# A change to a kernel

A Trainium2 kernel in Tile. Each change is traced through the code before it is run; then its result is given, and at the end why.

## The inputs

From the reference program:

~~~python
kernel_name = 'mk_adj_seq_d4_adj_128_81ed70'
~~~

The reference program's inputs, by name, type and shape:

~~~text
x: float32 [16, 1024, 128]
adj: int32 [1024, 1024]
L0_gnn_Wq: float32 [128, 128]
L0_gnn_Wk: float32 [128, 128]
L0_gnn_Wv: float32 [128, 128]
L0_gnn_Wo: float32 [128, 128]
L0_gnn_bo: float32 [128]
L0_gnn_ln1_g: float32 [128]
L0_gnn_ln1_b: float32 [128]
L0_gnn_W1: float32 [128, 256]
L0_gnn_b1: float32 [256]
L0_gnn_W2: float32 [256, 128]
L0_gnn_b2: float32 [128]
L0_gnn_ln2_g: float32 [128]
L0_gnn_ln2_b: float32 [128]
L1_gnn_W: float32 [128, 128]
L1_gnn_a_src: float32 [128]
L1_gnn_a_dst: float32 [128]
L1_gnn_ln_gamma: float32 [128]
L1_gnn_ln_beta: float32 [128]
L2_gnn_Wq: float32 [128, 128]
L2_gnn_Wk: float32 [128, 128]
L2_gnn_Wv: float32 [128, 128]
L2_gnn_Wo: float32 [128, 128]
L2_gnn_bo: float32 [128]
L2_gnn_ln1_g: float32 [128]
L2_gnn_ln1_b: float32 [128]
L2_gnn_W1: float32 [128, 256]
L2_gnn_b1: float32 [256]
L2_gnn_W2: float32 [256, 128]
L2_gnn_b2: float32 [128]
L2_gnn_ln2_g: float32 [128]
L2_gnn_ln2_b: float32 [128]
L3_gnn_Wq: float32 [128, 128]
L3_gnn_Wk: float32 [128, 128]
L3_gnn_Wv: float32 [128, 128]
L3_gnn_Wo: float32 [128, 128]
L3_gnn_bo: float32 [128]
L3_gnn_ln1_g: float32 [128]
L3_gnn_ln1_b: float32 [128]
L3_gnn_W1: float32 [128, 256]
L3_gnn_b1: float32 [256]
L3_gnn_W2: float32 [256, 128]
L3_gnn_b2: float32 [128]
L3_gnn_ln2_g: float32 [128]
L3_gnn_ln2_b: float32 [128]
~~~

## The kernel

This version passes the check below. Parts that the changes do not touch are left out, as marked.

~~~python
from contextlib import ExitStack
from itertools import islice
import numpy as np
import concourse.bacc as bacc
import concourse.bass as bass
import concourse.tile as tile
from concourse import mybir
from concourse._compat import with_exitstack
from concourse.hw_specs import get_activation_tables
from concourse.bass_utils import run_bass_kernel_spmd
from concourse.masks import make_identity
F32 = mybir.dt.float32
BF16 = mybir.dt.bfloat16
I32 = mybir.dt.int32
AF = mybir.ActivationFunctionType
ALU = mybir.AluOpType
PSUM = bass.MemoryType.PSUM
DRAM = bass.MemoryType.DRAM
P = 128
D = 128
H = 8
HD = 16
FF = 256
F = FF // P
EPS = 1e-5
SLOPE = 0.2
NEG = -(2.0**100)
FLOOR = -(2.0**99)
TINY = 1e-30
ATTN = ("Wq", "Wk", "Wv", "Wo", "bo", "ln1_g", "ln1_b", "W1", "b1", "W2", "b2", "ln2_g", "ln2_b")
GAT = ("W", "a_src", "a_dst", "ln_gamma", "ln_beta")
LAYERS = (("L0", ATTN), ("L1", GAT), ("L2", ATTN), ("L3", ATTN))
B = 16
N = 1024
T = N // P
GR = 2
G = B // GR
HF = 2
GH = G // HF
ROW = G * D
S = 4
J = P // 32
ROWS = (
# ... lines 44 to 48 left out
CAPS = (
# ... lines 50 to 52 left out
TOP = max(map(max, CAPS))
QUADS = TOP // S
MIX = J
def row_of(t, j):
    return ROWS[j][t]
SORTED_CAPS = [0] * (T * J)
MOVES = [0] * (T * J)
# ... lines 60 to 63 left out
COUNT = [[c // S for c in _caps] for _caps in CAPS]
QUARTERS = []
for _t in range(T):
    _q = [(_j, _s) for _j in range(J) for _s in range(S * COUNT[_t][_j], CAPS[_t][_j])]
    _first = _q[0][0]
    QUARTERS.append(_q + [(_first, S * COUNT[_t][_first] + _s) for _s in range(len(_q), S)])
assert all(len(_q) == S for _q in QUARTERS)
SHARED = [sorted({j for j, _ in _q}) for _q in QUARTERS]
PIECES = []
for _t in range(T):
    _c = [(_j, _r) for _r in range(QUADS) for _j in (0, 2, 1, 3) if COUNT[_t][_j] > _r]
    PIECES.append([sorted(_c[_k : _k + 2]) for _k in range(0, len(_c), 2)])
    PIECES[_t].insert(3, [(MIX, 0)])
PLACE = {
    (_t, *_c): _n for _t in range(T) for _n, _c in enumerate(sum(PIECES[_t], []))
}
MOST = max(sum(map(len, _pieces)) for _pieces in PIECES)
MARK = {}
for _t in range(T):
    for _j in range(J):
        for _r in range(COUNT[_t][_j]):
            MARK[_t, _j, _r] = len(MARK)
    for _j in SHARED[_t]:
        MARK[_t, MIX, _j] = len(MARK)
def of_piece(v, piece):
    a, b = piece[0][0], piece[-1][0]
    if len(piece) == 2 and a == b:
        return v[:, a : a + 1].to_broadcast([v.shape[0], 2, v.shape[2]])
    return v[:, a : b + 1 : max(b - a, 1)]
STEPS = 13
GRAPH_STEPS = 7
LATE = (1, 1, 2, 2)
EDGES = 4
AHEAD = 4
LIMIT = 1e25
BOTH = list(get_activation_tables("gen3")).index("natural_log_exp_and_others")
def rows_of(v, n=P):
    return bass.AP(tensor=v.tensor, offset=v.offset, ap=[[0, n], [1, v.shape[0]]])
@with_exitstack
def sparse_path(ctx: ExitStack, tc: tile.TileContext, a: dict, out: bass.AP, flag):
    nc = tc.nc
    const = ctx.enter_context(tc.tile_pool(name="const", bufs=1))
    dram = ctx.enter_context(tc.tile_pool(name="dram", bufs=1, space=DRAM))
    banks = ctx.enter_context(tc.tile_pool(name="banks", bufs=4, space=PSUM))
    ybanks = ctx.enter_context(tc.tile_pool(name="ybanks", bufs=2, space=PSUM))
    accs = ctx.enter_context(tc.tile_pool(name="accs", bufs=1, space=PSUM))
    def bank(shape):
        return banks.tile(shape, F32, tag="ps", name="ps")
    ident = const.tile([P, P], F32, name="ident")
    make_identity(nc, ident)
    centre = const.tile([P, P], F32, name="centre")
    nc.vector.tensor_scalar(centre, ident, 1.0 / D, None, ALU.subtract)
    rep = const.tile([P, J, S, 32], F32, name="rep")
# ... lines 117 to 122 left out
    def rep_of(j, whole=False):
        q = slice(0, P) if whole else slice(32 * j, 32 * j + 32)
        return rep[q, j].rearrange("p s n -> p (s n)")
# ... lines 126 to 131 left out
    root = const.tile([P, 1], F32, name="root")
    nc.vector.memset(root, (EPS / D) ** 0.5)
    idx = const.tile([P, 2, T, J, QUADS], I32, name="idx")
    marks = const.tile([P, len(MARK), 32], F32, name="marks")
    nc.gpsimd.memset(marks, 0.0)
    places = const.tile([P, GR, T], I32, name="places")
    halves = const.tile([P, HF], I32, name="halves")
    bad = const.tile([P, T], F32, name="bad")
    seen = const.tile([P, 2, G * H], F32, name="seen")
    nc.gpsimd.memset(seen, 0.0)
    wts = ctx.enter_context(tc.tile_pool(name="wts", bufs=2))
    states = ctx.enter_context(tc.tile_pool(name="states", bufs=2))
    inputs = ctx.enter_context(tc.tile_pool(name="inputs", bufs=4))
    gathers = ctx.enter_context(tc.tile_pool(name="gathers", bufs=EDGES))
    reps = ctx.enter_context(tc.tile_pool(name="reps", bufs=2))
    ones_ = ctx.enter_context(tc.tile_pool(name="ones_", bufs=1))
    twos = ctx.enter_context(tc.tile_pool(name="twos", bufs=2))
    exps = ctx.enter_context(tc.tile_pool(name="exps", bufs=2))
    scratch = ctx.enter_context(ExitStack())
    s1 = scratch.enter_context(tc.tile_pool(name="s1", bufs=1))
    s3 = scratch.enter_context(tc.tile_pool(name="s3", bufs=3))
    def gather_buffer():
        return gathers.tile([P, max(4 * ROW, J * (ROW + G))], F32, tag="e", name="e")
    little = const.tile([P, T * TOP + 32 + 4 * J * QUADS], F32, name="little")
    at = [0]
    def some(*shape, dtype=F32):
        n = at[0]
        at[0] += int(np.prod(shape))
        t = little[:, n : at[0]]
        t = t if dtype == F32 else t.bitcast(dtype)
        return t.rearrange("p (j k) -> p j k", k=shape[-1])
# ... lines 163 to 165 left out
    def fetch_edges(fetch):
        edges = s3.tile([P, N], I32, tag="edges", name="edges")
        fetch(edges)
        return edges
    def graph(wide):
        def by_columns(t):
            return fetch_edges(
                lambda e: nc.sync.dma_start(e, a["adj"][t * P : (t + 1) * P, :])
            )
# ... lines 175 to 182 left out
        cols_i = s1.tile([P, 2, T], I32, name="cols_i")
# ... lines 184 to 188 left out
        caps = s1.tile([P, T + T * J], F32, name="caps")
        cols = s1.tile([P, 2, T], F32, name="cols")
        nid = s1.tile([P, T], F32, name="nid")
        three = s1.tile([P, T, 3], BF16, name="three")
        deg = s1.tile([P, T], F32, name="deg")
        for t in range(T):
# ... lines 195 to 197 left out
            if t + 3 < T:
                ahead.append(by_columns(t + 3))
            if t == 4:
                nc.sync.dma_start(caps, a["caps"])
# ... lines 202 to 219 left out
        def over_partitions(col):
            ps = bank([T, P])
            nc.tensor.transpose(ps, col, ident)
            turn = s1.tile([T, P], F32, tag="turn", name="turn")
            nc.vector.tensor_copy(turn, ps)
            dst = accs.tile([P, HF, GH * D], F32, tag="acc", name="acc")
            dst = dst.rearrange("p h d -> p (h d)")
            for t in range(T):
                nc.tensor.matmul(
                    dst[:, t * P : (t + 1) * P], sel[:, t, :], turn, start=True, stop=True
                )
            return dst
        key = s1.tile([P, T], F32, name="key")
        nc.vector.scalar_tensor_tensor(key, deg, float(N), nid, ALU.mult, ALU.subtract)
        keys = over_partitions(key)
        rank = s1.tile([P, T], F32, name="rank")
# ... lines 236 to 241 left out
        rank_i = s1.tile([P, T], I32, name="rank_i")
        ranks = s1.tile([P, T], F32, name="ranks")
# ... lines 244 to 258 left out
        where = s1.tile([P, T], F32, name="where")
        nc.vector.tensor_reduce(where, which, mybir.AxisListType.X, ALU.add)
        nc.vector.tensor_tensor(where, where, rank, ALU.add)
        pack = s1.tile([P, T], F32, name="pack")
        nc.vector.tensor_scalar(pack, nid, -1.0, float(2 * N * N + N), ALU.mult, ALU.add)
        nc.vector.scalar_tensor_tensor(pack, where, -2.0 * N, pack, ALU.mult, ALU.add)
        perm = s1.tile([P, T, N], BF16, name="perm")
        ids = bank([P, T, 3])
        for t in range(T):
            nc.vector.tensor_scalar(perm[:, t, :], iota, rank[:, t : t + 1], None, ALU.is_equal)
            for q in range(T):
                if t == 0 and q == 0:
                    zeros = lists[:, 0, :].bitcast(BF16)[:, : T * 3]
                    nc.tensor.matmul(
# ... lines 273 to 275 left out
                nc.tensor.matmul(
                    ids[:, q, :], perm[:, t, q * P : (q + 1) * P], three[:, t, :],
                    start=False, stop=(t == T - 1 and q == T - 1),
                )
            if t == 0:
# ... lines 281 to 283 left out
        node = s1.tile([P, T], F32, name="node")
        sorted_ = s1.tile([P, T, 3], F32, name="sorted")
# ... lines 286 to 289 left out
        node_i = s1.tile([P, T], I32, name="node_i")
        nc.vector.tensor_copy(node_i, node)
        ahead = []
        def by_position(q):
            return fetch_edges(lambda e: nc.gpsimd.indirect_dma_start(
                out=e, out_offset=None, in_=a["adj"][:, :],
                in_offset=bass.IndirectOffsetOnAxis(ap=node_i[:, q : q + 1], axis=0),
            ))
        order = sorted({row_of(0, j) for j in range(J)})
        order += [q for q in range(T) if q not in order]
        ahead = [by_position(q) for q in order[:3]]
        there = s1.tile([P, T], F32, name="there")
# ... lines 302 to 315 left out
        low = s1.tile([P, T], F32, name="low")
# ... lines 317 to 320 left out
        for at, q in enumerate(order):
            v = vs[:, :N]
            nc.vector.scalar_tensor_tensor(v, ahead[at], 0.0, values, ALU.not_equal, ALU.mult)
            if at + 3 < T:
                ahead.append(by_position(order[at + 3]))
            top = -(-max(SORTED_CAPS[q * J : (q + 1) * J]) // 8) * 8
            for k in range(0, top, 8):
                nc.vector.max(lists[:, q, k : k + 8], v)
                if k + 8 < top:
                    last, v = v, vs[:, N:] if k % 16 == 0 else vs[:, :N]
                    nc.vector.match_replace(v, lists[:, q, k : k + 8], last, 0.0)
                yield 1
            if 0 < at < 5:
                yield ("load", "spread", "queries", "slots")[at - 1]
    def slots():
        def spread(q):
            ps = bank([P, J, TOP])
            for j in range(J):
                nc.tensor.matmul(
                    ps[:, j, :], rep_of(j, True), lists[:, row_of(q, j), :],
                    start=True, stop=True,
                )
            return ps
# ... lines 344 to 362 left out
            def flat(v):
                return v.rearrange("p j k -> p (j k)")
# ... lines 365 to 391 left out
    def centred(t, width):
        m = wts.tile([P, width // D], F32, tag=f"mean{width // D}", name="mean")
        rows = t.rearrange("p (f d) -> p f d", d=D)
        nc.vector.tensor_reduce(m, rows, mybir.AxisListType.X, ALU.add)
        nc.vector.tensor_scalar(m, m, 1.0 / D, None, ALU.mult)
        nc.vector.tensor_tensor(
            rows, rows, m.rearrange("p (f o) -> p f o", o=1).to_broadcast([P, width // D, D]),
            ALU.subtract,
        )
    def load_weights(layer):
        t = wts.tile([P, 2 * D], F32, tag="Wkv", name="Wkv")
# ... lines 403 to 406 left out
        for name in ATTN:
            src = a[f"{layer}_gnn_{name}"]
            if name in ("Wq", "Wo", "W1"):
                t = wts.tile([P, src.shape[1]], F32, tag=name, name=name)
                nc.sync.dma_start(t, src)
            elif name == "W2":
                t = wts.tile([P, F, D], F32, tag=name, name=name)
                nc.sync.dma_start(t, src.rearrange("(f p) d -> p f d", p=P))
            elif name == "b1":
                t = wts.tile([P, F], F32, tag=name, name=name)
                with nc.allow_non_contiguous_dma(reason="a bias, once"):
                    nc.sync.dma_start(t, src.rearrange("(f p) -> p f", p=P))
            elif name.startswith("ln") or name in ("b2", "bo"):
                t = wts.tile([P, 1], F32, tag=name, name=name)
                nc.sync.dma_start(t, src.rearrange("(p o) -> p o", o=1))
            else:
                continue
            w[layer, name] = t
        yield
# ... lines 426 to 436 left out
    wg = const.tile([P, D + 2], F32, name="wg")
    def load_graph_weights():
        for name in GAT[3:]:
            t = const.tile([P, 1], F32, name=name)
# ... lines 441 to 443 left out
        ends = const.tile([P, 2], F32, name="ends")
# ... lines 445 to 452 left out
        wgT = wts.tile([P, P], F32, tag="Wo", name="wgT")
# ... lines 454 to 460 left out
    for l, (_, names) in enumerate(LAYERS):
        for g in range(GR):
            width = 2 * ROW if names is ATTN else ROW + G
            tables[l, g] = dram.tile([N, width], F32, name=f"table{l}{g}")
    kept = {
        (l, g): dram.tile([T, P, HF, GH * P], F32, name=f"kept{l}{g}")
        for l in range(1, len(LAYERS)) for g in range(GR)
    }
    xs = {}
    srcs = {}
    def project(l, g, t, h, x, kv=None):
# ... lines 472 to 474 left out
        if LAYERS[l][1] is ATTN:
            if kv is None:
                kv = twos.tile([P, 2, GH, D], F32, tag="kv", name="kv")
# ... lines 478 to 494 left out
        kv = twos.tile([P, GH * D + GH], F32, tag="kv", name="kv")
        if h == 0:
            srcs[g, t] = const.tile([P, G], F32, name=f"src{g}{t}")
# ... lines 498 to 507 left out
            )
            at = h * GH + i
            nc.scalar.copy(
                srcs[g, t][:, at : at + 2].rearrange("p (g o) -> p g o", o=1), ps[:, :, D + 1 :]
            )
            yield
        nc.sync.dma_start(table[:, h * GH * D : (h + 1) * GH * D], kv[:, : GH * D])
        nc.sync.dma_start(table[:, ROW + h * GH : ROW + (h + 1) * GH], kv[:, GH * D :])
    def normed(y, dve=False):
        z = twos.tile([P, GH, D], F32, tag="o", name="z")
        total = smalls.tile([P, GH], F32, tag="total", name="total")
        if dve:
            nc.vector.tensor_copy(z, y)
            nc.vector.tensor_tensor(z, z, y, ALU.mult)
            nc.vector.tensor_reduce(total, z, mybir.AxisListType.X, ALU.add)
            nc.vector.tensor_scalar(total, total, 1.0 / D, EPS, ALU.mult, ALU.add)
        else:
            for i in range(GH):
                nc.scalar.activation(
                    z[:, i, :], y[:, i, :], AF.Square, scale=D**-0.5, bias=root,
                    accum_out=total[:, i : i + 1],
                )
        yield
        rstd = smalls.tile([P, GH], F32, tag="rstd", name="rstd")
        nc.scalar.activation(rstd, total, AF.Ln)
        nc.scalar.activation(rstd, rstd, AF.Exp, scale=-0.5)
        if dve:
            nc.vector.tensor_tensor(
                z, y,
                rstd.rearrange("p (g o) -> p g o", o=1).to_broadcast([P, GH, D]), ALU.mult,
            )
            return z
        for i in range(GH):
            nc.scalar.activation(z[:, i, :], y[:, i, :], AF.Copy, scale=rstd[:, i : i + 1])
        return z
    def turned(z, dst, gain=None, shift=None, dve=False):
        ps = bank([P, GH, P])
        for i in range(GH):
            nc.tensor.transpose(ps[:, i, :], z[:, i, :], ident)
        if dve and gain is None:
            nc.vector.tensor_copy(dst, ps)
        elif dve:
            nc.vector.tensor_scalar(dst, ps, gain, shift, ALU.mult, ALU.add)
        elif gain is None:
            nc.scalar.copy(dst, ps)
        else:
            nc.scalar.activation(dst, ps, AF.Identity, bias=shift, scale=gain)
    def over_graphs(v):
        return v.rearrange("p (o d) -> p o d", o=1).to_broadcast([P, GH, D])
    leaving = {}
    def finish(l, g, t, h, z, gain, shift, dve=False):
        if l + 1 < len(LAYERS):
            wanted[0] = True
            while held[0]:
                advance(slow)
            wanted[0] = False
            busy[0] += 1
            xn = states.tile([P, GH, P], F32, tag="xT", name="xT")
            turned(z, xn, gain, shift)
            yield "free"
            yield from project(l + 1, g, t, h, xn)
            busy[0] -= 1
            return
        xn = states.tile([P, GH, P], F32, tag="xT", name="xT")
        turned(z, xn, gain, shift, dve)
        yield
        if h == 0:
            leaving[g, t] = twos.tile([P, HF, GH, D], F32, tag="kv", name="outs")
        o = leaving[g, t]
        turned(xn, o[:, h], dve=dve)
        yield
        yield
        if (l, g, t) == units[-1]:
            nc.gpsimd.indirect_dma_start(
                out=out.rearrange("n (k c) -> (n k) c", k=GR * HF),
                out_offset=bass.IndirectOffsetOnAxis(ap=halves[:, h : h + 1], axis=0),
                in_=o[:, h].rearrange("p g d -> p (g d)"), in_offset=None,
            )
        elif h + 1 == HF:
            nc.gpsimd.indirect_dma_start(
                out=out.rearrange("n (k c) -> (n k) c", k=GR),
                out_offset=bass.IndirectOffsetOnAxis(ap=places[:, g, t : t + 1], axis=0),
                in_=o.rearrange("p h g d -> p (h g d)"), in_offset=None,
            )
    def hidden():
        return ones_.tile([P, F * GH * P], F32, tag="f1", name="f1")
    def queries_of_shared():
        return ones_.tile([P, ROW], F32, tag="qx", name="qx")
    def attention_tail(l, g, t, h, o):
        layer = LAYERS[l][0]
        p = {n: w[layer, n] for n in ATTN if (layer, n) in w}
        xt = xs[l, g, t][:, h]
        last = (l, g, t) == units[-1]
        dve = last and h > 0
        for _ in range(0 if last else h):
            yield
        oT = twos.tile([P, GH, P], F32, tag="oT", name="oT")
        turned(o, oT, dve=dve)
        if dve:
            nc.vector.tensor_scalar(xt, xt, p["bo"], None, ALU.add)
        else:
            nc.scalar.activation(xt, xt, AF.Identity, bias=p["bo"])
        yield
        ps = ybanks.tile([P, GH, D], F32, tag="yps", name="yps")
        for i in range(GH):
            nc.tensor.matmul(ps[:, i, :], oT[:, i, :], p["Wo"], start=True, stop=False)
            nc.tensor.matmul(ps[:, i, :], xt[:, i, :], centre, start=False, stop=True)
        yield
        z = yield from normed(ps, dve)
        yield
        x1 = twos.tile([P, GH, P], F32, tag="oT", name="x1")
        turned(z, x1, p["ln1_g"], p["ln1_b"], dve)
        yield
        f1 = (queries_of_shared if dve else hidden)().rearrange("p (f c) -> p f c", f=F)
        for f in range(F):
            ps = bank([P, GH * P])
            nc.tensor.matmul(
                ps, p["W1"][:, f * P : (f + 1) * P], x1.rearrange("p g n -> p (g n)"),
                start=True, stop=True,
            )
            if dve:
                nc.vector.tensor_scalar(
                    f1[:, f, :], ps, p["b1"][:, f : f + 1], 0.0, ALU.add, ALU.max
                )
            else:
                nc.scalar.activation(f1[:, f, :], ps, AF.Relu, bias=p["b1"][:, f : f + 1])
        yield
        ps = ybanks.tile([P, GH, D], F32, tag="yps", name="yps")
        for i in range(GH):
            for f in range(F):
                nc.tensor.matmul(
                    ps[:, i, :], f1[:, f, i * P : (i + 1) * P], p["W2"][:, f, :],
                    start=(f == 0), stop=False,
                )
            nc.tensor.matmul(ps[:, i, :], x1[:, i, :], centre, start=False, stop=True)
        yield
        z = yield from normed(ps, dve)
        yield
        yield from finish(l, g, t, h, z, p["ln2_g"], p["ln2_b"], dve)
    def graph_tail(l, g, t, h, o):
        for _ in range(h):
            yield
        ps = ybanks.tile([P, GH, D], F32, tag="yps", name="yps")
        nc.tensor.matmul(
            ps.rearrange("p g d -> p (g d)"), ident, o.rearrange("p g d -> p (g d)"),
            start=True, stop=False,
        )
        for i in range(GH):
            nc.tensor.matmul(
                ps[:, i, :], xs[l, g, t][:, h, i, :], centre, start=False, stop=(i == GH - 1)
            )
        yield
        z = yield from normed(ps)
        yield
        yield from finish(l, g, t, h, z, w["L1", "ln_gamma"], w["L1", "ln_beta"])
    def natural(g, t, h, rows, kv=None):
        xn = states.tile([P, GH, P], F32, tag="xT", name="xT")
        turned(rows, xn)
        yield
        yield from project(0, g, t, h, xn, kv)
    def columns(g, h, n=1):
        at = (g * HF + h) * GH * D
        return slice(at, at + n * GH * D)
    busy, held, wanted = [0], [False], [False]
    def at_leisure(g):
        def fetch(k):
            rows = ones_.tile([P, GH, D], F32, tag=("xg", "xh")[k % 2], name="xg")
            if k < T * HF:
                nc.sync.dma_start(
                    rows.rearrange("p g d -> p (g d)"),
                    a["x"][k // HF * P : (k // HF + 1) * P, columns(g, k % HF)],
                )
            return rows
        ahead = [fetch(0), fetch(1)]
        yield
        for k in range(T * HF):
            steps = natural(g, k // HF, k % HF, ahead.pop(0))
            held[0] = True
            next(steps)
            ahead.append(fetch(k + 2))
            yield
            yield from steps
            held[0] = False
            if wanted[0]:
                yield
    def at_once(g):
        spare = reps.tile([P, J, ROW], F32, tag="qr", name="spare")
        def fetch(t):
            if t < T:
                nc.sync.dma_start(
                    spare[:, t % J, :], a["x"][t * P : (t + 1) * P, columns(g, 0, HF)]
                )
        for t in range(3):
            fetch(t)
        yield
        for t in range(T):
            fetch(t + 3)
            rows = spare[:, t % J, :].rearrange("p (h g d) -> p h g d", h=HF, g=GH)
            both = []
            for h in range(HF):
                kv = None
                if h:
                    kv = (hidden, queries_of_shared)[t % 2]()
                    kv = kv.rearrange("p (c g d) -> p c g d", c=2, d=D)
                both.append(natural(g, t, h, rows[:, h], kv))
            while both:
                advance(both)
                yield
    def exponents():
        return exps.tile([P, MOST * G * H], F32, tag="ex", name="ex")
    units = [(l, g, t) for l in range(len(LAYERS)) for g in range(GR) for t in range(T)]
    parts = []
    for u, (l, g, t) in enumerate(units):
        todo = list(PIECES[t])
        while todo:
            some = [todo.pop(0)]
            if LAYERS[l][1] is GAT and todo and sum(map(len, some + todo[:1])) <= J:
                some.append(todo.pop(0))
            parts.append((u, some))
    es, prs, exs, qs, qx, ofs, accums = {}, {}, {}, {}, {}, {}, {}
    def is_attention(u):
        return LAYERS[units[u][0]][1] is ATTN
    def loaded(u):
        if u >= len(units):
            return
        l, g, t = units[u]
        xs[units[u]] = inputs.tile([P, HF, GH, P], F32, tag="x", name="x")
        if l == 0:
            x = xs[units[u]]
            nc.gpsimd.indirect_dma_start(
                out=x.rearrange("p h g d -> p (h g d)"), out_offset=None,
                in_=a["x"].rearrange("n (k c) -> (n k) c", k=GR),
                in_offset=bass.IndirectOffsetOnAxis(ap=places[:, g, t : t + 1], axis=0),
            )
            for h in range(HF):
                yield "idle"
                yield "idle"
                yield
                turned(x[:, h], x[:, h])
# ... lines 747 to 752 left out
    def queries(u):
        l, g, t = units[u]
        if not is_attention(u):
# ... lines 756 to 758 left out
            for s, (j, _) in enumerate(QUARTERS[t]):
                at = slice(32 * s, 32 * s + 32)
                nc.tensor.matmul(
                    ps[at, MIX, :], rep_of(j, True)[:, at], srcs[g, t], start=True, stop=True
                )
            ofs[u] = smalls.tile([P, J + 1, G], F32, tag="of", name="of")
            nc.scalar.copy(ofs[u], ps)
            return
        qs[u] = reps.tile([P, J, ROW], F32, tag="qr", name="qr")
        for h in range(HF):
            q = ones_.tile([P, GH * D], F32, tag="q", name="q")
            ps = bank([P, GH, D])
            for i in range(GH):
                nc.tensor.matmul(
                    ps[:, i, :], xs[l, g, t][:, h, i, :], w[LAYERS[l][0], "Wq"],
                    start=True, stop=True,
                )
            nc.scalar.copy(q, ps.rearrange("p g d -> p (g d)"))
            yield
            pss = []
            for j in range(J):
                ps = bank([P, GH * D])
                nc.tensor.matmul(ps, rep_of(j), q[32 * j : 32 * j + 32], start=True, stop=True)
                pss.append(ps)
            for j in range(J):
                nc.scalar.copy(qs[u][:, j, h * GH * D : (h + 1) * GH * D], pss[j])
            yield
    def shared(u):
        qx[u] = queries_of_shared()
        of = [j for j, _ in QUARTERS[units[u][2]]]
        for j in sorted(set(of)):
            at = slice(32 * of.index(j), 32 * (S - of[::-1].index(j)))
            if of[: S].count(j) * 32 == at.stop - at.start:
                nc.sync.dma_start(qx[u][at], qs[u][at, j, :])
                continue
            for s in range(S):
                if of[s] == j:
                    at = slice(32 * s, 32 * s + 32)
                    nc.sync.dma_start(qx[u][at], qs[u][at, j, :])
    def gathered(i):
        if i >= len(parts):
            return
        u, pieces = parts[i]
        if u == T:
            while slow:
                while busy[0] and not held[0]:
                    advance(tails)
                advance(slow)
        l, g, t = units[u]
        width = tables[l, g].shape[1]
        many = 2 if is_attention(u) else J
        e = gather_buffer()
        es[i] = e[:, : many * width].rearrange("p (k c) -> p k c", k=many)
# ... lines 812 to 821 left out
    def products(i):
        u, (piece,) = parts[i]
        n = len(piece)
        prs[i] = [prods.tile([P, 2, ROW], F32, tag="pr", name="pr")]
        nc.vector.tensor_tensor(
            prs[i][0][:, :n, :], es[i][:, :n, :ROW],
            qx[u].rearrange("p (o c) -> p o c", o=1) if (MIX, 0) in piece
            else of_piece(qs[u], piece),
            ALU.mult,
        )
    def exs_of(i):
        u, pieces = parts[i]
        t = units[u][2]
        c, n = PLACE[(t, *pieces[0][0])], sum(map(len, pieces))
        return exs[u][:, c : c + n, :], n
    def exponentials(i):
        u, pieces = parts[i]
        t = units[u][2]
        heads = H if is_attention(u) else 1
        sc = smalls.tile([P, es[i].shape[1], G * heads], F32, tag="sc", name="sc")
        if u not in exs:
            exs[u] = exponents()[:, : MOST * G * heads].rearrange("p (c a) -> p c a", a=G * heads)
        ex, n = exs_of(i)
        if is_attention(u):
            nc.vector.tensor_reduce(
                sc[:, :n, :], prs[i][0][:, :n, :].rearrange("p k (a d) -> p k a d", d=HD),
# ... lines 848 to 850 left out
        else:
            k = 0
            for piece in pieces:
                m = k + len(piece)
                nc.vector.tensor_tensor(
                    sc[:, k:m, :], es[i][:, k:m, ROW:], of_piece(ofs[u], piece), ALU.add
# ... lines 857 to 862 left out
    def weighted(i, k0):
# ... lines 864 to 867 left out
        m = min(2, n - k0)
        base, d = (ROW, HD) if is_attention(u) else (0, D)
        if not is_attention(u):
            prs.setdefault(i, []).append(prods.tile([P, 2, ROW], F32, tag="pr", name="pr"))
# ... lines 872 to 879 left out
    def marked(t, chunk, outs, rhss):
        j, r = chunk
        for mark, j in (
            [(MARK[t, j, r], j)] if j < J else [(MARK[t, MIX, k], k) for k in SHARED[t]]
        ):
            mine = [c for c in sum(PIECES[t], []) if c[0] == j or c[0] == MIX and j in SHARED[t]]
            nc.tensor.matmul(
                outs[32 * j : 32 * j + 32], marks[:, mark, :], rhss,
                start=(chunk == mine[0]), stop=(chunk == mine[-1]),
            )
    def summed(i):
        u, pieces = parts[i]
        t = units[u][2]
        r = pieces[-1][-1][1]
        if is_attention(u) and i + 1 < len(parts) and pieces[-1][-1][0] != MIX:
            v, ((first, *_), *_) = parts[i + 1]
            if v == u and first[1] == r and first[0] != MIX and i - 1 not in prs:
                return
        if u not in accums:
            accums[u] = accs.tile([P, HF, GH * D], F32, tag="acc", name="acc")
        chunks = []
        for k in range(i, -1, -1):
            if k not in prs:
                break
            tiles = prs.pop(k)
            chunks = [
                (c, tiles[n // 2][:, n % 2, :]) for n, c in enumerate(sum(parts[k][1], []))
            ] + chunks
        for h in range(HF):
            for c, rows in chunks:
                marked(t, c, accums[u][:, h, :], rows[:, h * GH * D : (h + 1) * GH * D])
    def divided(u):
        l, g, t = units[u]
        heads, d = (H, HD) if is_attention(u) else (1, D)
        den = bank([P, G * heads])
        for n, c in enumerate(sum(PIECES[t], [])):
            marked(t, c, den, exs[u][:, n, :])
        both = smalls.tile([P, 2, G * heads], F32, tag="both", name="both")
        yield
        nc.vector.reciprocal(both[:, 1, :], den)
        for h in range(HF):
            o = twos.tile([P, GH, D], F32, tag="o", name="o")
            nc.vector.tensor_tensor(
                o.rearrange("p g (a d) -> p (g a) d", d=d),
                accums[u][:, h, :].rearrange("p (a d) -> p a d", d=d),
                both[:, 1, h * GH * heads : (h + 1) * GH * heads]
                .rearrange("p (a o) -> p a o", o=1)
                .to_broadcast([P, GH * heads, d]),
                ALU.mult,
            )
            tails.append((attention_tail if heads > 1 else graph_tail)(l, g, t, h, o))
        nc.scalar.copy(both[:, 0, :], den)
        yield
        n = G * heads
        nc.gpsimd.tensor_tensor(seen[:, :, :n], seen[:, :, :n], both, ALU.add)
    tails = []
    fronts = []
    loads = []
    slow = []
    free = []
    def advance(gens):
        for gen in list(gens):
            got = next(gen, "end")
            if got == "end":
                gens.remove(gen)
            elif got == "free":
                free.append(gen)
    pace = [0.0, 0.0]
    def idle():
        return slow if held[0] or not busy[0] else []
    def others():
        pace[0] += pace[1]
        while pace[0] >= 1.0:
            advance(tails)
            pace[0] -= 1.0
        while True:
            gens = fronts or loads or idle()
            if not gens:
                break
            got = next(gens[0], "end")
            if got == "end":
                gens.pop(0)
                continue
            if got == "idle":
                advance(idle())
            break
        for _ in range(eager[0]):
            advance(idle())
    eager = [1]
    with tc.manual_schedule():
        wide = [gather_buffer() for _ in range(EDGES)]
        setup, entry, weights = graph(wide), at_once(0), load_weights("L0")
        next(setup)
        next(weights)
        next(entry)
        more = [weights, load_graph_weights()]
        rest = slots()
        for i, room in enumerate(setup):
            if i == T:
                for gen in more:
                    next(gen)
            if room == "load":
                for _ in loaded(0):
                    next(entry, None)
            elif room == "queries":
                for _ in entry:
                    pass
                for _ in queries(0):
                    pass
            elif isinstance(room, str):
                next(rest)
            else:
                for _ in range(room):
                    next(entry, None)
        for _ in entry:
            pass
        scratch.close()
        prods = ctx.enter_context(tc.tile_pool(name="prods", bufs=4))
        smalls = ctx.enter_context(tc.tile_pool(name="smalls", bufs=3))
        slow.append(at_leisure(1))
        second = loaded(1)
        next(second)
        for i in range(AHEAD - 1):
            gathered(i)
# ... lines 1004 to 1008 left out
        for i in range(len(parts) + 2):
            here = i < len(parts)
            u = parts[i][0] if here else len(units)
            if here:
                l = units[u][0]
                eager[0] = 1 if u < 2 else 0
                if i and parts[i - 1][0] != u:
                    begun = i
                    if u < T - 1:
                        fronts.append(islice(rest, 4))
                    if l + 1 < len(LAYERS) and LAYERS[l + 1][1] is ATTN:
                        if units[u][1:] == (0, 1):
                            more = load_weights(LAYERS[l + 1][0])
                            next(more)
                            next(more)
                        if units[u][1:] == (0, 4):
                            fronts.append(more)
                if is_attention(u):
                    products(i)
            if i > 1:
                summed(i - 2)
                done = parts[i - 2][0]
                if parts[i - 1 : i] == [] or parts[i - 1][0] != done:
                    closing = divided(done)
                    next(closing)
            others()
            if here:
                exponentials(i)
            if here and i == begun + 1:
                if is_attention(u):
                    shared(u)
                while loads:
                    advance(loads)
                if u + 1 < len(units):
                    fronts.append(queries(u + 1))
                loads.append(loaded(u + 2))
                if u:
                    advance(loads)
            others()
            if 0 < i <= len(parts):
                weighted(i - 1, 0)
                if not is_attention(parts[i - 1][0]):
                    others()
                    weighted(i - 1, 2)
                gathered(i - 1 + AHEAD)
                for _ in sizes:
                    pass
            if closing is not None and here:
                while any(gen not in free for gen in tails):
                    advance(tails)
                next(closing)
                sizes, closing = closing, None
                passes = 3 if is_attention(u) else 4
                steps = STEPS if is_attention(done) else GRAPH_STEPS
                steps -= LATE[units[done][0]]
                pace[:] = 0.0, steps / (passes * sum(part[0] == u for part in parts) - 1)
            others()
            if i + 1 >= len(parts) or parts[i + 1][0] != u:
                while fronts:
                    advance(fronts)
        while tails:
            advance(tails)
        for _ in closing:
            pass
        while tails:
            advance(tails)
    fine = smalls.tile([P, 2, G * H], F32, tag="both", name="fine")
    nc.vector.tensor_scalar(fine, seen, LIMIT, None, ALU.is_lt)
    counts = const.tile([P, 3], F32, name="counts")
    nc.vector.tensor_reduce(counts[:, 0:1], fine, mybir.AxisListType.XY, ALU.min)
    nc.vector.tensor_reduce(counts[:, 1:2], bad, mybir.AxisListType.X, ALU.max)
    nc.vector.tensor_scalar(counts[:, 2:3], counts[:, 0:1], -1.0, 1.0, ALU.mult, ALU.add)
    nc.vector.tensor_tensor(counts[:, 0:1], counts[:, 2:3], counts[:, 1:2], ALU.add)
    one = const.tile([P, 1], F32, name="one")
    nc.vector.memset(one, 1.0)
    ps = bank([1, 1])
    nc.tensor.matmul(ps, counts[:, 0:1], one, start=True, stop=True)
    nc.vector.tensor_copy(flag, ps)
@with_exitstack
def dense_path(ctx: ExitStack, tc: tile.TileContext, a: dict, out: bass.AP):
    nc = tc.nc
    adj = a["adj"]
    x = a["x"].rearrange("n (b d) -> b n d", d=D)
    out = out.rearrange("n (b d) -> b n d", d=D)
    HS = 32
    G = 2
    J = H // G
    W = 512
    NW = N // W
    TW = W // P
    assert NW == 2
    const = ctx.enter_context(tc.tile_pool(name="const", bufs=1))
    two = ctx.enter_context(tc.tile_pool(name="two", bufs=2))
    nodes = ctx.enter_context(tc.tile_pool(name="nodes", bufs=4))
    one = ctx.enter_context(tc.tile_pool(name="one", bufs=1))
    probs = ctx.enter_context(tc.tile_pool(name="probs", bufs=4))
    small = ctx.enter_context(tc.tile_pool(name="small", bufs=4))
    big = ctx.enter_context(tc.tile_pool(name="big", bufs=3, space=PSUM))
    sm = ctx.enter_context(tc.tile_pool(name="sm", bufs=2, space=PSUM))
    def bank(shape, dtype=F32):
        return sm.tile(shape, dtype, tag="sm", name="ps")
    def rows(v, n=P):
        return bass.AP(tensor=v.tensor, offset=v.offset, ap=[[0, n], [1, v.shape[0]]])
    def over_nodes(t):
        return t.rearrange("p (o d) -> p o d", o=1).to_broadcast([P, T, D])
    ident = const.tile([P, P], F32, name="ident")
    make_identity(nc, ident)
    identb = const.tile([P, P], BF16, name="identb")
    nc.vector.tensor_copy(identb, ident)
    behind = const.tile([P, 1], F32, name="behind")
# ... lines 1119 to 1121 left out
    power = const.tile([P, T], F32, name="power")
    nc.vector.memset(power, -0.5)
    tops, vals = [], []
    for i in range(2):
        t = const.tile([P, T, G, P], F32, name=f"top{i}")
        nc.gpsimd.memset(t, 0.0)
        tops.append(t)
        v = const.tile([P, T, H, HS], F32, name=f"val{i}")
        nc.gpsimd.memset(v, 0.0)
        nc.gpsimd.memset(v[:, :, :, HD : HD + 1], 1.0)
        vals.append(v)
    mask = const.tile([P, T, N], BF16, name="mask")
    maskT = const.tile([P, T, N], BF16, name="maskT")
    for t in range(T):
        edges = probs.tile([P, N], I32, tag="p", name="edges")
# ... lines 1137 to 1144 left out
    for layer, names in LAYERS:
        for name in names:
            src = a[f"{layer}_gnn_{name}"]
            tag = f"{layer}{name}"
            if name in ("Wq", "Wk"):
                t = const.tile([P, G, J, HS], F32, name=tag)
# ... lines 1151 to 1156 left out
            elif name in ("Wv", "Wo", "W", "W1"):
                t = const.tile([P, src.shape[1]], F32, name=tag)
                nc.sync.dma_start(t, src)
            elif name == "W2":
                t = const.tile([P, F, D], F32, name=tag)
                nc.sync.dma_start(t, src.rearrange("(f p) d -> p f d", p=P))
            elif name == "b1":
                t = const.tile([P, F], F32, name=tag)
                with nc.allow_non_contiguous_dma(reason="a bias, once"):
                    nc.sync.dma_start(t, src.rearrange("(f p) -> p f", p=P))
            elif name == "a_src":
                t = const.tile([P, 1], F32, name=tag)
                nc.sync.dma_start(t, src.rearrange("(p o) -> p o", o=1))
            elif name == "a_dst":
                c = const.tile([P, 1], F32, name=tag + "c")
                nc.sync.dma_start(c, src.rearrange("(p o) -> p o", o=1))
                t = const.tile([P, P], F32, name=tag)
                nc.vector.tensor_copy(t, c.to_broadcast([P, P]))
            else:
                t = const.tile([P, D], F32, name=tag)
                nc.sync.dma_start(t, rows(src))
            w[layer, name] = t
    def transposed(src, dst):
        for i in range(NW):
            ps = bank([P, TW, P])
            for k in range(TW):
                nc.tensor.transpose(ps[:, k, :], src[:, i * TW + k, :], ident)
            nc.scalar.copy(dst[:, i * W : (i + 1) * W], ps.rearrange("p k n -> p (k n)"))
    def layer_norm(y, gain, shift, dst):
        mv = small.tile([P, T, 2], F32, tag="mv", name="mv")
        for t in range(T):
            st = small.tile([P, 6], F32, tag="st", name="st")
            nc.vector.bn_stats(st, y[:, t, :])
            nc.vector.bn_aggr(mv[:, t, :], st)
        rstd = small.tile([P, T], F32, tag="rstd", name="rstd")
# ... lines 1192 to 1199 left out
    def attention(p, xr, i):
        top, val = tops[i % 2], vals[i % 2]
        xT = one.tile([P, N], F32, tag="xT", name="xT")
        transposed(xr, xT)
        xb = one.tile([P, T, D], F32, tag="xb", name="xb")
        nc.gpsimd.tensor_tensor(xb, xr, over_nodes(p["bo"]), ALU.add)
        q = two.tile([P, G, N], F32, tag="q", name="q")
        k = two.tile([P, G, N], F32, tag="k", name="k")
# ... lines 1208 to 1231 left out
        for t in range(T):
            for g in range(G):
                so_far = small.tile([P, J], F32, tag="so_far", name="so_far")
                for c in range(NW):
                    cols = slice(c * W, (c + 1) * W)
                    s = [big.tile([P, 2, W], F32, tag="big", name="s") for _ in range(J // 2)]
# ... lines 1238 to 1243 left out
                    for j in range(J):
                        at = j * HS + HD
                        last = c == NW - 1
                        nc.vector.tensor_tensor_reduce(
                            out=s[j // 2][:, j % 2, :], in0=s[j // 2][:, j % 2, :], in1=mask[:, t, cols],
                            scale=1.0, scalar=so_far[:, j : j + 1] if c else FLOOR,
                            op0=ALU.add, op1=ALU.max,
                            accum_out=top[:, t, g, at : at + 1] if last else so_far[:, j : j + 1],
                        )
        for g in range(G):
# ... lines 1254 to 1261 left out
        o = one.tile([P, T, D], F32, tag="o", name="o")
        for g in range(G):
            for c in range(NW):
# ... lines 1265 to 1267 left out
                def scores(t):
                    s = [big.tile([P, 2, W], F32, tag="big", name="s") for _ in range(J // 2)]
# ... lines 1270 to 1279 left out
                    for half in range(J // 2):
                        e[t, half] = probs.tile([P, 2, W], F32, tag="p", name="e")
# ... lines 1282 to 1291 left out
                sums = two.tile([P, W], F32, tag="sums", name="sums")
# ... lines 1293 to 1298 left out
                rec = small.tile([P, TW, J, 1], F32, tag="rec", name="rec")
# ... lines 1300 to 1308 left out
        oT = one.tile([P, N], F32, tag="oT", name="oT")
        transposed(o, oT)
        y = one.tile([P, T, D], F32, tag="y", name="y")
# ... lines 1312 to 1321 left out
        x1 = one.tile([P, T, D], F32, tag="oT", name="x1")
        layer_norm(y, p["ln1_g"], p["ln1_b"], x1)
        x1T = one.tile([P, N], F32, tag="x1T", name="x1T")
        transposed(x1, x1T)
        nc.gpsimd.tensor_tensor(x1, x1, over_nodes(p["b2"]), ALU.add)
        f1 = one.tile([P, F, N], F32, tag="f1", name="f1")
# ... lines 1328 to 1335 left out
        y = one.tile([P, T, D], F32, tag="y", name="y")
# ... lines 1337 to 1348 left out
        xn = nodes.tile([P, T, D], F32, tag="x", name="x")
        layer_norm(y, p["ln2_g"], p["ln2_b"], xn)
        return xn
    def graph_attention(p, xr, i):
        xT = one.tile([P, N], F32, tag="xT", name="xT")
        transposed(xr, xT)
        h = one.tile([P, T, D], F32, tag="o", name="h")
        hT = one.tile([P, N], F32, tag="oT", name="hT")
        to = one.tile([P, N], F32, tag="x1T", name="to")
# ... lines 1358 to 1377 left out
        of = small.tile([P, T], F32, tag="of", name="of")
        nc.vector.tensor_copy(of, ps)
        y = one.tile([P, T, D], F32, tag="y", name="y")
        for t in range(T):
            s = probs.tile([P, N], F32, tag="p", name="s")
            nc.scalar.activation(s, to, AF.Identity, bias=of[:, t : t + 1])
            nc.vector.scalar_tensor_tensor(s, s, SLOPE, s, ALU.mult, ALU.max)
            m = small.tile([P, 1], F32, tag="m", name="m")
# ... lines 1386 to 1389 left out
            neg = small.tile([P, 1], F32, tag="neg", name="neg")
            nc.vector.tensor_scalar(neg, m, -1.0, None, ALU.mult)
            total = small.tile([P, 1], F32, tag="total", name="total")
            e = probs.tile([P, N], F32, tag="p", name="e")
            nc.scalar.activation(e, s, AF.Exp, bias=neg, accum_out=total)
            eT = two.tile([P, T, P], F32, tag="eT", name="eT")
# ... lines 1396 to 1404 left out
            rec = small.tile([P, 1], F32, tag="rec1", name="rec")
# ... lines 1406 to 1411 left out
        xn = nodes.tile([P, T, D], F32, tag="x", name="x")
        layer_norm(y, p["ln_gamma"], p["ln_beta"], xn)
        return xn
    with tc.For_i(0, B, 2) as b0:
        xr = []
        for b in range(2):
            t = nodes.tile([P, T, D], F32, tag="x", name="x")
            nc.sync.dma_start(
                t, x[bass.ds(b0 + b, 1)].rearrange("o (t p) d -> p (o t) d", p=P)
            )
            xr.append(t)
        i = 0
        for layer, names in LAYERS:
            p = {name: w[layer, name] for name in names}
            for b in range(2):
                xr[b] = (attention if names is ATTN else graph_attention)(p, xr[b], i)
                i += 1
        for b in range(2):
# ... lines 1430 to 1432 left out
def kernel(**inputs):
    nc = bacc.Bacc("TRN2", target_bir_lowering=False, num_devices=1, dynamic_dma_scratch_size=8192)
    arrays, aps = {}, {}
    def given(name, v):
        v = np.ascontiguousarray(v)
        arrays[f"in_{name}"] = v
        aps[name] = nc.dram_tensor(
            f"in_{name}", v.shape, mybir.dt.from_np(v.dtype), kind="ExternalInput"
        ).ap()
# ... lines 1442 to 1447 left out
    out = nc.dram_tensor("out", [N, B * D], F32, kind="ExternalOutput").ap()
    with tile.TileContext(nc) as tc:
        with tc.tile_pool(name="last", bufs=1) as last:
            flag = last.tile([1, 1], I32, name="flag")
# ... lines 1452 to 1458 left out
~~~

## The check

Each version is built for the chip and then run in the instruction-level simulator with its race detector on. The run must end, and the outputs must be finite and agree with the reference within bounds. A version can fail by a data race, a semaphore race, a deadlock, NaN or inf, wrong values, a read of memory that it has not written, or a refusal by the build. The simulator fills memory that was never written with NaN and refuses most reads of bytes that still belong to an earlier tile. Tile gives a tile its slot at its first write; tiles of one tag take their slots in the order in which the code first writes them, while other ready work may be reordered; a deadlock over slots is found when the kernel is built.

## Change 1, to the kernel above

~~~diff
--- before.py
+++ after.py
@@ -531,6 +531,7 @@
         rstd = smalls.tile([P, GH], F32, tag="rstd", name="rstd")
         nc.scalar.activation(rstd, total, AF.Ln)
         nc.scalar.activation(rstd, rstd, AF.Exp, scale=-0.5)
+        yield
         if dve:
             nc.vector.tensor_tensor(
                 z, y,
@@ -599,10 +600,9 @@
         xt = xs[l, g, t][:, h]
         last = (l, g, t) == units[-1]
         dve = last and h > 0
-        for _ in range(0 if last else h):
-            yield
         oT = twos.tile([P, GH, P], F32, tag="oT", name="oT")
         turned(o, oT, dve=dve)
+        yield
         if dve:
             nc.vector.tensor_scalar(xt, xt, p["bo"], None, ALU.add)
         else:
@@ -631,7 +631,7 @@
                 )
             else:
                 nc.scalar.activation(f1[:, f, :], ps, AF.Relu, bias=p["b1"][:, f : f + 1])
-        yield
+            yield
         ps = ybanks.tile([P, GH, D], F32, tag="yps", name="yps")
         for i in range(GH):
             for f in range(F):
@@ -640,7 +640,8 @@
                     start=(f == 0), stop=False,
                 )
             nc.tensor.matmul(ps[:, i, :], x1[:, i, :], centre, start=False, stop=True)
-        yield
+            if i % 2:
+                yield
         z = yield from normed(ps, dve)
         yield
         yield from finish(l, g, t, h, z, p["ln2_g"], p["ln2_b"], dve)
@@ -713,6 +714,9 @@
             while both:
                 advance(both)
                 yield
+    PLAN = (
+        "aaq", "abbq", "abq", "aabq", "abbq", "aabq", "aabbq", "abbq", "aabq", "abbq", "abq", "abq", "abq", "bq", "q",
+    )
     def exponents():
         return exps.tile([P, MOST * G * H], F32, tag="ex", name="ex")
     units = [(l, g, t) for l in range(len(LAYERS)) for g in range(GR) for t in range(T)]
@@ -782,7 +786,8 @@
                 pss.append(ps)
             for j in range(J):
                 nc.scalar.copy(qs[u][:, j, h * GH * D : (h + 1) * GH * D], pss[j])
-            yield
+                if j % 2:
+                    yield
     def shared(u):
         qx[u] = queries_of_shared()
         of = [j for j, _ in QUARTERS[units[u][2]]]
@@ -928,6 +933,7 @@
                 ALU.mult,
             )
             tails.append((attention_tail if heads > 1 else graph_tail)(l, g, t, h, o))
+            half_of[tails[-1]] = h
         nc.scalar.copy(both[:, 0, :], den)
         yield
         n = G * heads
@@ -945,13 +951,41 @@
             elif got == "free":
                 free.append(gen)
     pace = [0.0, 0.0]
+    opening = [None]
+    half_of = {}
+    def step(gen, gens):
+        got = next(gen, "end")
+        if got == "end":
+            gens.remove(gen)
+        elif got == "free":
+            free.append(gen)
+    def planned():
+        n = opening[0]
+        opening[0] += 1
+        for c in PLAN[n] if n < len(PLAN) else "abq":
+            if c == "q":
+                aside()
+                continue
+            for gen in tails:
+                if half_of[gen] == "ab".index(c):
+                    step(gen, tails)
+                    break
     def idle():
         return slow if held[0] or not busy[0] else []
     def others():
+        if opening[0] is not None:
+            planned()
+            for _ in range(eager[0]):
+                advance(idle())
+            return
         pace[0] += pace[1]
         while pace[0] >= 1.0:
             advance(tails)
             pace[0] -= 1.0
+        aside()
+        for _ in range(eager[0]):
+            advance(idle())
+    def aside():
         while True:
             gens = fronts or loads or idle()
             if not gens:
@@ -963,8 +997,6 @@
             if got == "idle":
                 advance(idle())
             break
-        for _ in range(eager[0]):
-            advance(idle())
     eager = [1]
     with tc.manual_schedule():
         wide = [gather_buffer() for _ in range(EDGES)]
@@ -1062,6 +1094,7 @@
                 steps = STEPS if is_attention(done) else GRAPH_STEPS
                 steps -= LATE[units[done][0]]
                 pace[:] = 0.0, steps / (passes * sum(part[0] == u for part in parts) - 1)
+                opening[0] = 0 if is_attention(done) and is_attention(u) else None
             others()
             if i + 1 >= len(parts) or parts[i + 1][0] != u:
                 while fronts:
~~~

### Trace

1. Hunks in order.
 - `normed`: a `yield` between the `AF.Exp` on `rstd` and the multiply; touches `rstd` (`smalls`, 3 slots), `z` (tag "o", `twos`, 2 slots), `ps` (tag "yps", 2 banks).
 - `attention_tail`: the delay `for _ in range(0 if last else h)` goes; a `yield` after `turned(o, oT)`; one `yield` per `f` instead of one after both; in the W2 loop a `yield` after each odd `i`.
 - `PLAN`: a tuple of strings.
 - `queries`: a `yield` after each odd `j`, instead of one per `h`.
 - `divided`: `half_of[tails[-1]] = h`.
 - `others`/`planned`/`aside`/`step`: a planned order of tails for attention after attention.
 - main loop: `opening[0]` set to 0 or None.

2. Yield counts. HF = 2, GR = 2, B = 16, G = 8, GH = 4. In `attention_tail` with F = 2, the new segments are: oT transposes | `xt` bias | Wo matmuls | square (in `normed`) | Ln/Exp | scale | x1 | f=0 | f=1 | W2 for i=0,1 | W2 for i=2,3 | square | Ln/Exp | scale | finish. The two statements after the scale, `return z` then `yield`, end the sixth segment. So `next` calls to reach `finish`'s first part: 15th call runs `turned(z, xn)` and yields "free". PLAN supplies: counting a's: 2,1,1,2,1,2,2,1,2,1,1,1,1 = 18; b's: 0,2,1,1,2,1,2,2,1,2,1,1,1,1 = 18. Both exceed 15, so tails normally reach "free" within the plan if it has enough `others` calls.

3. Order of slots under tag "o". `divided` allocates o for h=0 and h=1 (2 slots), both first written there. `z` in half a is then first written at its fourth call: slot 0 must be freed by the last reader of o(h=0), the transposes of a's first call. Next z in half b needs o(h=1), read by b's first call. Question: can some z be first written before the reader of the tile it displaces is emitted? PLAN: others call 0 is "aa" (a1,a2); call 1 "abb": a3, b1, b2; call 2 "ab": a4, b3; call 3 "aab": a5,a6,b4. So a4 (z of a into slot of o0) comes after a1; b4 into o1 after b1. Then a's second z (a12) displaces a's first z, last read at x1 transposes a7; b's second z (b12) displaces b's first, read at b7.
 Cumulative a after each call: 2,3,4,6,7,9,11,12,14,15,16,17,18. b: 0,2,3,4,6,7,9,11,12,14,15,16,17,18. At call 7 a=12 and b=11 with order "abb": a12 then b10, b11. z2a written at a12 is the fifth tile: the order of allocations o0,o1,za,zb,za2,zb2; za2 displaces za (read a7), zb2 at b12 (call 8) displaces zb (read b7, call 5). That closes.

4. Tag "oT" (twos, 2 slots): oT_a a1, oT_b b1, x1_a a7, x1_b b7. x1_a displaces oT_a, read at a3: emitted. x1_b displaces oT_b, read at b3: emitted. The next unit's oT_a displaces x1_a, read at the a11 centre matmul; closes when the tails end earlier.

5. Tag "f1" (`ones_`, 1 slot): `hidden()` is allocated at a8, written a8 and a9, read a10, a11. b8 writes a new f1 in the same slot: it is safe if emitted after a11, the last read of f1_a. Cumulative counts: call 5 a=9, b=7; call 6 "aabb": a10, a11, b8, b9. So a11 precedes b8 by one letter. It closes exactly, which matches the string's shape. The next release: f1_b read b10, b11 (call 7); nobody else uses "f1" there, while `at_once` is over.

6. Tag "yps" (2 banks): y1_a a3, read a4 (square) and a6 (scale); y1_b b3, read b4, b6; y2_a first written at a10, displaces y1_a: read ended at a6. y2_b at b10 (call 7) displaces y1_b, b6 at call 4. Good. The next unit's y1_a at its a3 displaces y2_a, read at a14. Held over two segments now, still emitted by a15.

7. Is the alternation always followed outside the plan? For `opening[0] is None` (a graph unit done, or the current unit is GAT) `others` uses `pace` with `advance(tails)`, which steps all tails equally, without the removed h delay. This happens when done is attention and u is GAT: the last unit of L0 followed by the first of L1. Done is (L0,1,7), u is (L1,0,0): `opening[0] = None`, tails are two `attention_tail` generators with no stagger, both stepped in lockstep a,b. Run it: a1,b1; a2,b2; ...; a8 writes f1_a for f=0, then b8 allocates f1_b and its first write goes to the single "f1" slot before a9, a10, a11 exist in program order.

8. What happens at that point? `ones_` has bufs=1, so f1_b's slot is f1_a's, whose release depends on all accessors of f1_a: the writes in a8 and a9, the W2 matmuls in a10 and a11. In program order b8 (relu of f=0 into f1_b, on ScalarE) precedes a9's relu into f1_a on the same engine. The main loop runs under `tc.manual_schedule()`, so instructions keep the written order. ScalarE's b8 needs f1_a released; f1_a's release needs a9's relu, which is behind b8 on the strict FIFO ScalarE. That is a cycle over the slot.

9. Check that the old code did not have this and that nothing rescues it. Previously one segment wrote both f, and the next segment read all of f1; with delay h=1, b trailed a by one call, so in one `advance` a's W2 segment ran before b's f1 segment. The delay loop closed it. Now the delay is gone and f1 lives over four segments (8 to 11).
 Does dve rescue it? `dve` is only true for `units[-1]` with h > 0, where `queries_of_shared` is used (tag "qx"). Not for (L0,1,7).
 Do both generators step in one `advance`? `for gen in list(gens)` steps each once. Neither is delayed. After the last `others`, `while any(gen not in free for gen in tails): advance(tails)` is lockstep as well.

10. The plan itself may also fall back to lockstep: calls to `others` per part are three for attention. Parts per unit from PIECES are at least the chunks in pairs plus the MIX piece; CAPS are left out, so the count is not formed. The insert at index 3 suggests at least four pieces, that is about 11 remaining calls or more. After 7 calls f1 is past the danger, so early attention units appear sound.

11. First unit transitions: before the first `divided`, `opening[0]` is None and tails is empty. Between `next(closing)` at i-2 (o's multiplies are emitted only in the second `next`), `opening` gets 0 after the tails are appended, so `half_of[gen]` is always set before `planned` reads it. Graph tails also get `half_of`. When an L1 unit follows, `opening` None remains. No KeyError. Could old tails linger from the previous unit while a letter picks them? A "free" tail with the same half is picked first, being earlier in the list; `project(l + 1)` segments then eat letters a or b. The number of leftover segments lies in omitted lines of `project`, so this stays unquantified.

12. The other new pieces: `queries` yields between copies of `pss` banks: four `ps` banks of `banks` (bufs=4) held over a yield. With j=0,1 copied, then a yield, then j=2,3 copied. Between, a tail's `bank()` takes the oldest bank, pss[0], already copied; one segment uses one bank per `turned`, and f segments one each. Two letters before the next "q" could need banks 0 and 1, both copied. Call 6, "aabb": a10, a11 use yps; b8, b9 use bank() twice: two banks, fine. In call 3 "aab" no bank. Not needed for the verdict.

13. Weighing. The L0→L1 transition runs two unstaggered attention tails with one "f1" slot: b8's first write waits for f1_a's release, and that release waits for a9 to a11, placed behind it in the manual order. This is certain on the printed lines and would be found at the build as a slot deadlock. The possible bank pressure of step 12 would be of the same kind. The forecast is a deadlock.

Verdict before the run: it deadlocks (chance of passing: 7 in 100).

### Result

The version deadlocked.

~~~text
DeadlockException: Deadlock detected!
Tile f1_6925 (needed by I-6928, InstActivation from kernel.py::633) is waiting for a slot of tag 'f1' (without tag= or offset=, a tile's tag is its name) of pool 'ones_' (bufs=1); all of that tag's slots are held by f1_6921.
Tile e_7140 (needed by I-7143, InstDMACopy from kernel.py::820) is waiting for a slot of tag 'e' (without tag= or offset=, a tile's tag is its name) of pool 'gathers' (bufs=4); all of that tag's slots are held by e_6762, e_6844, e_6931, e_7038.
If the tiles on a line above must be live at the same time, raise bufs= for their tag or give some of them another tag.
  line 1482, in kernel: with tile.TileContext(nc) as tc:
~~~

## Trying a fix

Steps 7 to 9 found this. `f1_6921` is half a's tile and `f1_6925` half b's; its first write is I-6928, the Relu. `e_7140` likely waits only behind that stall. One repair is to keep b8 after a11 when no plan staggers the halves, without undoing the finer segments.

~~~diff
--- before.py
+++ after.py
@@ -601,4 +601,6 @@
         last = (l, g, t) == units[-1]
         dve = last and h > 0
+        for _ in range(0 if last or opening[0] is not None else 3 * h):
+            yield
         oT = twos.tile([P, GH, P], F32, tag="oT", name="oT")
         turned(o, oT, dve=dve)
~~~

With three delay calls, b8 falls in the eleventh advance, after a11 in the same pass, so `f1` is released first. `opening` is set before either tail starts. The pairs of `o`, `oT` and `yps` slots also close at this lag. The closing loop drains the longer delay. Planned units and the last unit stay as they are. The remaining risk is a second slot fault from left-out segments of `project` or a unit with few parts. Chance of passing: 77 in 100.

The patched version passed the check.

The run confirms that a stagger of `3 * h` where `opening[0]` is None ends the deadlock; the patched version was not run on a chip. The patch cures the fault and keeps the finer segments and the plan. At the L0 to L1 change the second half now trails the first by three calls. The closing `advance(tails)` still steps planned tails equally, which is safe only if the plan has got far enough; no run tested that alone.

## Why change 1 failed

Under `manual_schedule`, where the engine of the next tile's first write is one that it orders (here all are), a single-slot tile must have every use on that engine written before that write; the other way round, the write waits for an instruction behind it on its own engine. This follows from the code and the message. Before the change, one segment wrote both `f`, the next read all of `f1`, and the `h` delay kept the second half one call behind.

On a chip. The build stops while the instructions are being ordered, so no program exists and nothing reaches a chip.

On a chip. The build stops while the instructions are being ordered, so no program exists and nothing reaches a chip.

The trace in hindsight. The forecast was right, and by the true cause. Steps 7 and 8 decided it. Recounted, the 15 calls, the 18 letters for each half and the cumulative counts hold. The result bears out that the written order binds under `manual_schedule`, on which step 8 relied. Step 10 rested on the left-out `CAPS` for the number of parts, and step 11 on left-out lines of `project`. The bank pressure of step 12 caused no deadlock: the patched version keeps those `queries` yields and the same `PLAN` and passes, and the message names no bank.

To carry over. When a change splits the generator steps that fill and drain a single-slot tile and replaces a fixed stagger by a plan, check every path that still steps the generators equally, such as the branch taken when the plan is off.
